# A change to a kernel

A Trainium2 kernel in Tile for eight cores. Each change is traced through the code before it is run; then its result is given, and at the end why.

## The inputs

From the reference program:

~~~python
kernel_name = 'mk_conv_preact_d1_conv_nchw512_98533f'
_drawn_inputs = setup_float32
def setup_float32(seed: int = 0):
    np.random.seed(seed)
    _w = jnp.asarray
    def _rec_inputs():
        import jax
        import jax.numpy as jnp
        _gk = jax.random.key(0)
        x = -0.000125 + 0.9999 * jax.random.normal(jax.random.fold_in(_gk, 1), (16, 512, 64, 64), jnp.float32)
        return x
    x = _rec_inputs()
    def _L0_conv_setup():
        import jax, jax.numpy as jnp
        import numpy as np
        B, C, H, W = (16, 512, 64, 64)
        D = C // 8
        key = jax.random.key(0)
        ks = jax.random.split(key, 8)
        s = 0.02
        x = jax.random.normal(ks[0], (B, C, H, W), dtype=jnp.float32)
        Wq = jax.random.normal(ks[1], (D, C), dtype=jnp.float32) * s
        bq = jnp.zeros((D,), dtype=jnp.float32)
        Wk = jax.random.normal(ks[2], (D, C), dtype=jnp.float32) * s
        bk = jnp.zeros((D,), dtype=jnp.float32)
        Wv = jax.random.normal(ks[3], (C, C), dtype=jnp.float32) * s
        bv = jnp.zeros((C,), dtype=jnp.float32)
        gamma = jnp.full((1,), 0.5, dtype=jnp.float32)
        return {'x': x, 'Wq': Wq, 'bq': bq, 'Wk': Wk, 'bk': bk, 'Wv': Wv, 'bv': bv, 'gamma': gamma}
    _L0_conv_all = _L0_conv_setup()
    _L0_conv_in = {k: v for k, v in _L0_conv_all.items() if k in ('Wq', 'bq', 'Wk', 'bk', 'Wv', 'bv', 'gamma', )}
    del _L0_conv_all
    return {
        "x": x,
        "L0_conv_Wq": _L0_conv_in["Wq"],
        "L0_conv_bq": _L0_conv_in["bq"],
        "L0_conv_Wk": _L0_conv_in["Wk"],
        "L0_conv_bk": _L0_conv_in["bk"],
        "L0_conv_Wv": _L0_conv_in["Wv"],
        "L0_conv_bv": _L0_conv_in["bv"],
        "L0_conv_gamma": _L0_conv_in["gamma"],
    }
def setup_float32(seed=0):
    import zlib
    import numpy as np
    out = dict(_drawn_inputs(seed))
    spreads = {'L0_conv_bq': (0.0, 0.1), 'L0_conv_bk': (0.0, 0.1), 'L0_conv_bv': (0.0, 0.1)}
    factors = {}
    for name, (base, spread) in spreads.items():
        noise = np.random.default_rng([zlib.crc32(name.encode()), seed]).standard_normal(out[name].shape)
        drawn = base * np.exp(spread * noise) if base else spread * noise
        out[name] = jnp.asarray(drawn.astype(out[name].dtype))
    for name, factor in factors.items():
        out[name] = (out[name] * factor).astype(out[name].dtype)
    return out
def setup_inputs():
    return {k: jnp.asarray(v).astype(jnp.bfloat16) for k, v in setup_float32(0).items()}
~~~

## The kernel

This version passes the check below.

~~~python
import numpy as np
from concourse import bass, mybir
from concourse.libnrt import logical_to_physical_core_id
from concourse.replica_groups import PhysicalAddress
from concourse.kernels.custom_comms.operand import get_peer_info
ET = mybir.EngineType
ALU = mybir.AluOpType
AF = mybir.ActivationFunctionType
AX = mybir.AxisListType
BF = mybir.dt.bfloat16
F32 = mybir.dt.float32
DEPTH = 3
AHEAD = 4
TW = 514
SGROUPS = [[0], [1], [2, 3], [4, 5], [6, 7, 8, 9], [10, 11, 12, 13, 14, 15]]
TGROUPS = [[0], [1], [2, 3], [4, 5], [6, 7], [8, 9], [10, 11], [12, 13], [14, 15]]
def input_shard_spec():
    return {"x": (None, None, ("core_a", "core_b", "hbm"), None)}
def peer(arm, r):
    tgt = logical_to_physical_core_id(
        arm.logical - arm.logical % 8 + r, arm.node_id_4, trn_type="TRN2"
    )
    return get_peer_info(arm.pa, PhysicalAddress.from_phys(tgt, node_id=arm.node_id_4))
def one_engine(mask):
    return mask & -mask
def kernel(tc, ins, outs):
    nc = tc.nc
    x, out = ins["x"], outs[0]
    xi = x[:].rearrange("b (q c) h w -> b c q (h w)", c=128)
    o = out[:].rearrange("b (q c) h w -> b c q (h w)", c=128)
    cgrp = np.arange(128)[:, None] // 16 == np.arange(8)[None, :]
    ident_d = nc.inline_tensor(np.eye(128, dtype=np.float32), name="ident_c")
    gi_d = nc.inline_tensor((cgrp / 128.0).astype(np.float32), name="gi_c")
    ge_d = nc.inline_tensor(np.ascontiguousarray(cgrp.T).astype(np.float32), name="ge_c")
    ind_d = nc.inline_tensor(np.tile(np.eye(8), (16, 1)).astype(np.float32), name="ind_c")
    with (
        tc.sbuf_pool(name="const", bufs=1) as const,
        tc.sbuf_pool(name="xp", bufs=1) as xp,
        tc.sbuf_pool(name="ringp", bufs=1) as ringp,
        tc.sbuf_pool(name="vtp", bufs=1) as vtp,
        tc.sbuf_pool(name="stp", bufs=1) as stp,
        tc.sbuf_pool(name="small", bufs=2) as small,
        tc.sbuf_pool(name="xhp", bufs=3) as xhp,
        tc.sbuf_pool(name="qp", bufs=6) as qp,
        tc.sbuf_pool(name="xtp", bufs=2) as xtp,
        tc.sbuf_pool(name="msg", bufs=1) as msg,
        tc.psum_pool(name="ptp", bufs=2) as ptp,
        tc.psum_pool(name="pk", bufs=1) as pk,
        tc.psum_pool(name="pt", bufs=1) as pt,
        tc.psum_pool(name="psm", bufs=1) as psm,
        tc.psum_pool(name="pmm", bufs=3) as pmm,
        tc.manual_schedule(),
    ):
        xs = [xp.tile([128, 4, 512], BF, name=f"x{b}") for b in range(16)]
        ring = [[ringp.tile([128, 4, 512], BF, name=f"ring{d}_{r}") for r in range(1, 8)] for d in range(DEPTH)]
        vts = [vtp.tile([128, len(g), TW], BF, name=f"vt{i}") for i, g in enumerate(TGROUPS)]
        evs = [stp.tile([8, 8, len(g) * 8], F32, name=f"ev{i}") for i, g in enumerate(SGROUPS)]
        ap1 = stp.tile([128, 16, 4], F32, name="ap1")
        ab = stp.tile([128, 16, 4, 2], F32, name="ab")
        wqT = const.tile([128, 4, 128], BF, name="wqT")
        wkT = const.tile([128, 4, 64], BF, name="wkT")
        wvT = const.tile([128, 4, 512], BF, name="wvT")
        wqk = xhp.tile([128, 4, 512], BF, name="xh")[:, 0, :]
        bq = const.tile([128, 1], F32, name="bq")
        bkb = const.tile([128, 64], F32, name="bkb")
        bv = const.tile([1, 512], BF, name="bv")
        gam = const.tile([128, 1], F32, name="gam")
        ident = const.tile([128, 128], BF, name="ident")
        gi = const.tile([128, 8], F32, name="gi")
        ge = const.tile([8, 128], F32, name="ge")
        ind = const.tile([128, 8], BF, name="ind")
        ones = const.tile([128, 1], BF, name="ones")
        wv = xhp.tile([128, 4, 512], BF, name="xh")
        def load(*bs):
            for b in bs:
                nc.sync.keepalive_nop([nc.sync.lower_ap(xs[b - 2][:])])
                nc.sync.dma_start(out=xs[b][:], in_=xi[b])
        def gate(ap):
            nc.sync.clobber_nop([nc.sync.lower_ap(ap)])
        for q in range(4):
            nc.sync.dma_start(out=xs[0][:, q, :], in_=xi[0][:, q, :])
        nc.sync.dma_start(out=xs[1][:], in_=xi[1])
        nc.gpsimd.dma_start(ident[:], ident_d[:])
        nc.gpsimd.dma_start(ind[:], ind_d[:])
        nc.scalar.dma_start(out=gi[:], in_=gi_d[:])
        nc.scalar.dma_start(out=ge[:], in_=ge_d[:])
        nc.scalar.dma_start(out=wqk[0:64, :], in_=ins["L0_conv_Wq"][:, :])
        nc.scalar.dma_start(out=wqk[64:128, :], in_=ins["L0_conv_Wk"][:, :])
        nc.gpsimd.dma_start(bkb[:], ins["L0_conv_bk"][:].rearrange("(u d) -> u d", u=1).broadcast_to([128, 64]))
        nc.vector.memset(bq[:], 0.0)
        nc.vector.memset(wqT[:], 0.0)
        nc.vector.memset(ones[:], 1.0)
        nc.gpsimd.dma_start(bq[0:64, :], ins["L0_conv_bq"][:].rearrange("(d u) -> d u", u=1))
        nc.gpsimd.dma_start(gam[:], ins["L0_conv_gamma"][:].rearrange("(d u) -> d u", u=1).broadcast_to([128, 1]))
        nc.gpsimd.dma_start(bv[:], ins["L0_conv_bv"][:].rearrange("(u c) -> u c", u=1))
        shared = [t[:] for d in ring for t in d] + [t[:] for t in vts] + [t[:] for t in evs]
        nsem = 7 * DEPTH + 3 + len(SGROUPS) + 2 * len(TGROUPS) + 48
        with tc.collective(replica_groups=[list(range(8))], sems=nsem, shared_outs=shared) as cc:
            sems = list(cc.sems)
            arrive = [[sems.pop() for r in range(7)] for d in range(DEPTH)]
            credit = [sems.pop() for _ in range(3)]
            ssem = [sems.pop() for _ in SGROUPS]
            tsem = [sems.pop() for _ in TGROUPS]
            vsem = [sems.pop() for _ in TGROUPS]
            ysent = [[sems.pop() for _ in range(2)] for _ in range(16)]
            csent = [sems.pop() for _ in range(16)]
            xh, qt, tmsg = {}, {}, {}
            def weights():
                pw = ptp.tile([128, 2, 512], BF, name="tp")
                for cb in range(4):
                    nc.tensor.transpose(pw[:, 0, cb * 128:(cb + 1) * 128], wqk[:, cb * 128:(cb + 1) * 128], ident[:])
                pv = pw[:, 0, :].rearrange("p (a b) -> p a b", a=4)
                nc.scalar.copy(wkT[:], pv[:, :, 64:128])
                nc.scalar.copy(wqT[:, :, 0:64], pv[:, :, 0:64])
            def weights_v():
                for cp in range(2):
                    pw = ptp.tile([128, 2, 512], BF, name="tp")
                    for u in range(2):
                        cb = cp * 2 + u
                        for ob in range(4):
                            nc.tensor.transpose(pw[:, u, ob * 128:(ob + 1) * 128], wv[:, ob, cb * 128:(cb + 1) * 128], ident[:])
                    nc.scalar.copy(wvT[:, cp * 2:cp * 2 + 2, :], pw[:])
            gof = {b: (i, g.index(b)) for i, g in enumerate(SGROUPS) for b in g}
            mvs = {}
            def st(b):
                i, k = gof[b]
                if k == 0:
                    mvs[i] = msg.tile([128, 6, 4, 2], F32, name="mv")
                mv = mvs[i]
                bst = small.tile([128, 4, 6], F32, name="bst")
                for cb in range(4):
                    nc.vector.bn_stats(bst[:, cb, :], xs[b][:, cb, :])
                for cb in range(4):
                    nc.vector.bn_aggr(mv[:, k, cb, :], bst[:, cb, :])
            def s_send(i):
                n = len(SGROUPS[i])
                mv = mvs[i][:, 0:n]
                sq = msg.tile([128, 6, 4], F32, name="sq")[:, 0:n]
                nc.vector.tensor_tensor(sq[:], mv[:, :, :, 0], mv[:, :, :, 0], ALU.mult)
                nc.vector.tensor_tensor(mv[:, :, :, 1], mv[:, :, :, 1], sq[:], ALU.add)
                ps = psm.tile([128, 512], F32, name="sm")
                nc.tensor.matmul(ps[0:8, 0:8 * n], gi[:], mv.rearrange("p a b c -> p (a b c)"), start=True, stop=True)
                sm = msg.tile([8, 48], F32, name="sm")[:, 0:8 * n]
                nc.vector.tensor_copy(sm[:], ps[0:8, 0:8 * n])
                inc = cc.remote_dma_broadcast_einops(evs[i][:], sm[:], remote_sem=ssem[i], repeat="R p f -> S p R f")
                cc.wait_inc(ssem[i], inc, acquire=[evs[i][:]])
            def stage_a(i):
                g = SGROUPS[i]
                n = len(g)
                red = msg.tile([8, 48], F32, name="red")[:, 0:8 * n]
                nc.vector.tensor_reduce(red[:], evs[i][:].rearrange("p r f -> p f r"), AX.X, ALU.add)
                ps = psm.tile([128, 512], F32, name="sm")
                nc.tensor.matmul(ps[:, 0:8 * n], ge[:], red[:], start=True, stop=True)
                st = msg.tile([128, 6, 4, 2], F32, name="st")[:, 0:n]
                nc.vector.tensor_copy(st[:].rearrange("p a b c -> p (a b c)"), ps[:, 0:8 * n])
                av = ab[:, g[0]:g[0] + n]
                var = msg.tile([128, 6, 4], F32, name="var")[:, 0:n]
                nc.vector.tensor_tensor(var[:], st[:, :, :, 0], st[:, :, :, 0], ALU.mult)
                nc.vector.tensor_tensor(var[:], st[:, :, :, 1], var[:], ALU.subtract)
                nc.vector.tensor_scalar(var[:], var[:], 0.0, 1e-5, ALU.max, ALU.add)
                nc.scalar.activation(var[:], var[:], AF.Sqrt)
                nc.vector.reciprocal(av[:, :, :, 0], var[:])
                nc.vector.scalar_tensor_tensor(av[:, :, :, 1], st[:, :, :, 0], -1.0, av[:, :, :, 0], ALU.mult, ALU.mult)
                nc.vector.tensor_scalar(ap1[:, g[0]:g[0] + n], av[:, :, :, 0], 1.0, None, ALU.add)
            tof = {b: (i, g.index(b)) for i, g in enumerate(TGROUPS) for b in g}
            kps, kts, xTs = {}, {}, {}
            def xh_(b):
                h = xh[b] = xhp.tile([128, 4, 512], BF, name="xh")
                for cb in range(4):
                    nc.vector.tensor_scalar(h[:, cb, :], xs[b][:, cb, :], ab[:, b, cb, 0:1], ab[:, b, cb, 1:2], ALU.mult, ALU.add)
            def kt_(b):
                h = xh[b]
                kp = kps[b] = pk.tile([128, 4 * 64 + 1], F32, name="kp")
                for j in range(4):
                    for cb in range(4):
                        nc.tensor.matmul(kp[:, j * 64:(j + 1) * 64], h[:, cb, j * 128:(j + 1) * 128], wkT[:, cb, :], start=cb == 0, stop=cb == 3)
                kt = kts[b] = xtp.tile([128, 4, 64], BF, name="kt")
                nc.vector.tensor_tensor(
                    kt[:], kp[:, 0:256].rearrange("p (a b) -> p a b", a=4),
                    bkb[:].rearrange("p (u d) -> p u d", u=1).broadcast_to([128, 4, 64]), ALU.add)
            def tr_(b):
                h = xh[b]
                xTs[b] = []
                for p in range(2):
                    xps = ptp.tile([128, 2, 512], BF, name="tp")
                    for u in range(2):
                        j = p * 2 + u
                        for cb in range(4):
                            nc.tensor.transpose(xps[:, u, cb * 128:(cb + 1) * 128], h[:, cb, j * 128:(j + 1) * 128], ident[:])
                    t = xtp.tile([128, 2, 512], BF, name="xT")
                    nc.scalar.copy(t[:], xps[:])
                    xTs[b].append(t)
            tms = {}
            def tt_(b):
                i, k = tof[b]
                if k == 0:
                    tms[i] = small.tile([64, 2, TW], BF, name="tm")
                tm, kp, kt, xT = tms[i], kps[b], kts[b], xTs[b]
                tp = pt.tile([64, 512], F32, name="tp")
                for j in range(4):
                    nc.tensor.matmul(kp[0:64, 256:257], kt[:, j, :], ones[:], start=j == 0, stop=j == 3)
                for j in range(4):
                    nc.tensor.matmul(tp[:], kt[:, j, :], xT[j // 2][:, j % 2, :], start=j == 0, stop=j == 3)
                nc.scalar.copy(tm[:, k, 512:514], kp[0:64, 256:257].broadcast_to([64, 2]))
                nc.scalar.copy(tm[:, k, 0:512], tp[:])
            def t_send(i):
                n = len(TGROUPS[i])
                inc = cc.remote_dma_broadcast_einops(
                    vts[i][64:128].rearrange("p a b -> p (a b)"), tms[i][:, 0:n, :].rearrange("p a b -> p (a b)"),
                    remote_sem=tsem[i], rearrange="R (S p) f -> S (R p) f")
                cc.wait_inc(tsem[i], inc, acquire=[vts[i][64:128].rearrange("p a b -> p (a b)")])
            def uq_(b):
                ps = pmm.tile([128, 512], F32, name="mm")
                for cb in range(4):
                    nc.tensor.matmul(ps[:], wqT[:, cb, :], xh[b][:, cb, :], start=cb == 0, stop=cb == 3)
                qt[b] = qp.tile([128, 512], BF, name="qt")
                nc.scalar.activation(qt[b][:], ps[:], AF.Identity, bias=bq[:, 0:1])
                for cb in range(4):
                    nc.scalar.activation(xs[b][:, cb, :], xs[b][:, cb, :], AF.Identity, bias=ab[:, b, cb, 1:2], scale=ap1[:, b, cb:cb + 1])
            def stage_v(i):
                g = TGROUPS[i]
                n = len(g)
                vt = vts[i]
                ps = psm.tile([128, 512], F32, name="sm")
                for k in range(n):
                    for cb in range(4):
                        c0 = k * 32 + cb * 8
                        nc.tensor.matmul(ps[:, c0:c0 + 8], vt[64:128, k, cb * 128:(cb + 1) * 128], ind[64:128, :], start=True, stop=True)
                    nc.tensor.matmul(ps[0:1, 256 + k * 8:264 + k * 8], vt[64:128, k, 512:513], ind[64:128, :], start=True, stop=True)
                to = small.tile([128, 2, 4, 8], BF, name="to")
                ks = small.tile([1, 16], BF, name="ks")
                nc.vector.tensor_copy(to[:, 0:n].rearrange("p a b c -> p (a b c)"), ps[:, 0:n * 32])
                nc.vector.tensor_copy(ks[:, 0:n * 8], ps[0:1, 256:256 + n * 8])
                vm = msg.tile([8, 2, TW], BF, name="vm")
                nc.vector.memset(vm[:, :, 512:514], 0.0)
                for k in range(n):
                    vp = pmm.tile([128, 512], F32, name="mm")
                    for cb in range(4):
                        nc.tensor.matmul(vp[0:8, :], to[:, k, cb, :], wvT[:, cb, :], start=cb == 0, stop=False)
                    nc.tensor.matmul(vp[0:8, :], ks[:, k * 8:(k + 1) * 8], bv[:], start=False, stop=True)
                    nc.scalar.activation(vm[:, k, 0:512], vp[0:8, :], AF.Copy, scale=gam[0:8, 0:1])
                inc = cc.remote_dma_broadcast_einops(
                    vt[0:64].rearrange("p a b -> p (a b)"), vm[:, 0:n, :].rearrange("p a b -> p (a b)"),
                    remote_sem=vsem[i], repeat="R p f -> S (R p) f")
                cc.wait_inc(vsem[i], inc, acquire=[vt[0:64].rearrange("p a b -> p (a b)")])
                return vm
            def stage_y(i):
                for k, b in enumerate(TGROUPS[i]):
                    for cb in range(4):
                        ps = pmm.tile([128, 512], F32, name="mm")
                        nc.tensor.matmul(ps[:], vts[i][:, k, cb * 128:(cb + 1) * 128], qt[b][:], start=True, stop=True)
                        nc.vector.tensor_tensor(xs[b][:, cb, :], xs[b][:, cb, :], ps[:], ALU.add)
            stored_of = {}
            def send(b):
                slots = ring[b % DEPTH]
                sem = arrive[b % DEPTH]
                for arm in tc.SwitchCoreId([ET.Pool, ET.SP], n=256):
                    rank = arm.logical % 8
                    if rank:
                        p = peer(arm, 0)
                        mask = p.peer_dma_mask
                        done = ysent[b][mask.bit_count() // 16]
                        if b >= DEPTH:
                            cc.wait_inc(credit[b % 3], 1, block_collective=True)
                        cc.remote_dma(
                            slots[rank - 1][:], xs[b][:], remote_sem=sem[rank - 1], local_sem=done,
                            pid=p.peer_pid, routing_id=p.peer_routing_id, dma_engine_mask=mask,
                        )
                        cc.wait_inc(done, mask.bit_count(), acquire_for_writing=[xs[b][:]])
                        continue
                    cc.wait_entry_barrier(synchronizes=[])
                    stored = stored_of.setdefault(arm.logical, [])
                    for r in range(8):
                        src = slots[r - 1] if r else xs[b]
                        if r:
                            cc.wait_inc(sem[r - 1], peer(arm, r).peer_dma_mask.bit_count(), acquire=[src[:]])
                        if len(stored) >= AHEAD:
                            gate(stored[-AHEAD][:])
                        nc.sync.dma_start(out=o[b][:, :, r * 512:(r + 1) * 512], in_=src[:])
                        stored.append(src)
                    old = b - DEPTH + 1
                    if old >= 0 and old + DEPTH < 16:
                        for r in range(1, 8):
                            p = peer(arm, r)
                            cc.remote_sem_update(
                                credit[(old + DEPTH) % 3], pid=p.peer_pid, routing_id=p.peer_routing_id,
                                dma_engine_mask=one_engine(p.peer_dma_mask), release=[ring[old % DEPTH][r - 1][:]],
                                local_sem=csent[b],
                            )
                        cc.wait_inc(csent[b], 7, acquire_for_writing=[ones[:]])
            def sends(i):
                for b in TGROUPS[i]:
                    send(b)
            def t_all(i):
                for b in TGROUPS[i]:
                    xh_(b)
                for b in TGROUPS[i]:
                    kt_(b)
                    tr_(b)
                    tt_(b)
                t_send(i)
            st(0)
            s_send(0)
            nc.sync.keepalive_nop([nc.sync.lower_ap(evs[0][:])])
            nc.sync.dma_start(out=wv[:], in_=ins["L0_conv_Wv"][:, :].rearrange("(q o) c -> o q c", o=128))
            load(*range(2, 10))
            weights()
            st(1)
            s_send(1)
            stage_a(0)
            t_all(0)
            stage_a(1)
            xh_(1)
            uq_(0)
            kt_(1)
            tr_(1)
            st(2)
            weights_v()
            stage_v(0)
            tt_(1)
            t_send(1)
            st(3)
            s_send(2)
            stage_y(0)
            sends(0)
            load(10, 11)
            uq_(1)
            stage_v(1)
            stage_a(2)
            t_all(2)
            stage_y(1)
            sends(1)
            load(12, 13, 14, 15)
            uq_(2)
            uq_(3)
            st(4)
            st(5)
            s_send(3)
            last = len(TGROUPS) - 1
            for i in range(2, last + 1):
                stage_v(i)
                if i in (2, 3, 5):
                    stage_a({2: 3, 3: 4, 5: 5}[i])
                if i < last:
                    t_all(i + 1)
                    for b in TGROUPS[i + 1]:
                        uq_(b)
                stage_y(i)
                sends(i)
                for b in {2: (6, 7, 8, 9), 3: (10, 11, 12), 4: (13, 14, 15)}.get(i, ()):
                    st(b)
                if i in (2, 4):
                    s_send({2: 4, 4: 5}[i])
~~~

## The check

Each version is built for the chip and then run in the instruction-level simulator with its race detector on. The run must end, and the outputs must be finite and agree with the reference within bounds. A version can fail by a data race, a semaphore race, a deadlock, NaN or inf, wrong values, a read of memory that it has not written, or a refusal by the build. The simulator fills memory that was never written with NaN and refuses most reads of bytes that still belong to an earlier tile. Tile gives a tile its slot at its first write; tiles of one tag take their slots in the order in which the code first writes them, while other ready work may be reordered; a deadlock over slots is found when the kernel is built.

## Change 1, to the kernel above

~~~diff
--- before.py
+++ after.py
@@ -32,6 +32,11 @@
     ident_d = nc.inline_tensor(np.eye(128, dtype=np.float32), name="ident_c")
     gi_d = nc.inline_tensor((cgrp / 128.0).astype(np.float32), name="gi_c")
     ge_d = nc.inline_tensor(np.ascontiguousarray(cgrp.T).astype(np.float32), name="ge_c")
+    sel_np = np.zeros((64, 2, 8, 2, 8), dtype=np.float32)
+    for d in range(64):
+        for k in range(2):
+            sel_np[d, k, d // 8, k, d % 8] = 1.0
+    sel_d = nc.inline_tensor(sel_np.reshape(64, 2, 128), name="sel_c")
     ind_d = nc.inline_tensor(np.tile(np.eye(8), (16, 1)).astype(np.float32), name="ind_c")
     with (
         tc.sbuf_pool(name="const", bufs=1) as const,
@@ -41,8 +46,9 @@
         tc.sbuf_pool(name="stp", bufs=1) as stp,
         tc.sbuf_pool(name="small", bufs=2) as small,
         tc.sbuf_pool(name="xhp", bufs=3) as xhp,
-        tc.sbuf_pool(name="qp", bufs=6) as qp,
-        tc.sbuf_pool(name="xtp", bufs=2) as xtp,
+        tc.sbuf_pool(name="qp", bufs=4) as qp,
+        tc.sbuf_pool(name="ktp", bufs=2) as ktp,
+        tc.sbuf_pool(name="xtp", bufs=4) as xtp,
         tc.sbuf_pool(name="msg", bufs=1) as msg,
         tc.psum_pool(name="ptp", bufs=2) as ptp,
         tc.psum_pool(name="pk", bufs=1) as pk,
@@ -53,15 +59,16 @@
     ):
         xs = [xp.tile([128, 4, 512], BF, name=f"x{b}") for b in range(16)]
         ring = [[ringp.tile([128, 4, 512], BF, name=f"ring{d}_{r}") for r in range(1, 8)] for d in range(DEPTH)]
-        vts = [vtp.tile([128, len(g), TW], BF, name=f"vt{i}") for i, g in enumerate(TGROUPS)]
+        vks = [vtp.tile([128, 512], BF, name=f"vt{i}") for i in range(len(TGROUPS))]
+        trs = [vtp.tile([64, 2, TW], BF, name=f"tr{i}") for i in range(3)]
         evs = [stp.tile([8, 8, len(g) * 8], F32, name=f"ev{i}") for i, g in enumerate(SGROUPS)]
         ap1 = stp.tile([128, 16, 4], F32, name="ap1")
         ab = stp.tile([128, 16, 4, 2], F32, name="ab")
-        wqT = const.tile([128, 4, 128], BF, name="wqT")
+        wqT = const.tile([128, 2, 4, 128], BF, name="wqT")
         wkT = const.tile([128, 4, 64], BF, name="wkT")
         wvT = const.tile([128, 4, 512], BF, name="wvT")
         wqk = xhp.tile([128, 4, 512], BF, name="xh")[:, 0, :]
-        bq = const.tile([128, 1], F32, name="bq")
+        bq = const.tile([128, 2], F32, name="bq")
         bkb = const.tile([128, 64], F32, name="bkb")
         bv = const.tile([1, 512], BF, name="bv")
         gam = const.tile([128, 1], F32, name="gam")
@@ -87,13 +94,16 @@
         nc.scalar.dma_start(out=wqk[0:64, :], in_=ins["L0_conv_Wq"][:, :])
         nc.scalar.dma_start(out=wqk[64:128, :], in_=ins["L0_conv_Wk"][:, :])
         nc.gpsimd.dma_start(bkb[:], ins["L0_conv_bk"][:].rearrange("(u d) -> u d", u=1).broadcast_to([128, 64]))
-        nc.vector.memset(bq[:], 0.0)
         nc.vector.memset(wqT[:], 0.0)
         nc.vector.memset(ones[:], 1.0)
-        nc.gpsimd.dma_start(bq[0:64, :], ins["L0_conv_bq"][:].rearrange("(d u) -> d u", u=1))
+        bqs = const.tile([64, 1], F32, name="bqs")
+        bqh = const.tile([64, 2], BF, name="bqh")
+        sel = const.tile([64, 2, 128], BF, name="sel")
+        nc.gpsimd.dma_start(sel[:], sel_d[:])
+        nc.gpsimd.dma_start(bqs[:], ins["L0_conv_bq"][:].rearrange("(d u) -> d u", u=1))
         nc.gpsimd.dma_start(gam[:], ins["L0_conv_gamma"][:].rearrange("(d u) -> d u", u=1).broadcast_to([128, 1]))
         nc.gpsimd.dma_start(bv[:], ins["L0_conv_bv"][:].rearrange("(u c) -> u c", u=1))
-        shared = [t[:] for d in ring for t in d] + [t[:] for t in vts] + [t[:] for t in evs]
+        shared = [t[:] for d in ring for t in d] + [t[:] for t in vks] + [t[:] for t in trs] + [t[:] for t in evs]
         nsem = 7 * DEPTH + 3 + len(SGROUPS) + 2 * len(TGROUPS) + 48
         with tc.collective(replica_groups=[list(range(8))], sems=nsem, shared_outs=shared) as cc:
             sems = list(cc.sems)
@@ -111,7 +121,18 @@
                     nc.tensor.transpose(pw[:, 0, cb * 128:(cb + 1) * 128], wqk[:, cb * 128:(cb + 1) * 128], ident[:])
                 pv = pw[:, 0, :].rearrange("p (a b) -> p a b", a=4)
                 nc.scalar.copy(wkT[:], pv[:, :, 64:128])
-                nc.scalar.copy(wqT[:, :, 0:64], pv[:, :, 0:64])
+                for k in range(2):
+                    for cb in range(4):
+                        nc.vector.tensor_copy(
+                            wqT[:, k, cb].rearrange("p (r k e) -> p r k e", r=8, k=2)[:, :, k, :],
+                            pv[:, cb, 0:64].rearrange("p (r e) -> p r e", r=8))
+                nc.vector.tensor_copy(bqh[:, 0:1], bqs[:])
+                nc.vector.tensor_tensor(bqh[:, 1:2], bqs[:], bqh[:, 0:1], ALU.subtract)
+                pb = psm.tile([128, 512], F32, name="sm")
+                for k in range(2):
+                    for u in range(2):
+                        nc.tensor.matmul(pb[:, k:k + 1], sel[:, k, :], bqh[:, u:u + 1], start=u == 0, stop=u == 1)
+                nc.vector.tensor_copy(bq[:], pb[:, 0:2])
             def weights_v():
                 for cp in range(2):
                     pw = ptp.tile([128, 2, 512], BF, name="tp")
@@ -170,13 +191,16 @@
                     nc.vector.tensor_scalar(h[:, cb, :], xs[b][:, cb, :], ab[:, b, cb, 0:1], ab[:, b, cb, 1:2], ALU.mult, ALU.add)
             def kt_(b):
                 h = xh[b]
-                kp = kps[b] = pk.tile([128, 4 * 64 + 1], F32, name="kp")
+                i, k = tof[b]
+                if k == 0:
+                    kps[i] = pk.tile([128, 2, 256], F32, name="kp")
+                kp = kps[i][:, k, :]
                 for j in range(4):
                     for cb in range(4):
                         nc.tensor.matmul(kp[:, j * 64:(j + 1) * 64], h[:, cb, j * 128:(j + 1) * 128], wkT[:, cb, :], start=cb == 0, stop=cb == 3)
-                kt = kts[b] = xtp.tile([128, 4, 64], BF, name="kt")
+                kt = kts[b] = ktp.tile([128, 4, 64], BF, name="kt")
                 nc.vector.tensor_tensor(
-                    kt[:], kp[:, 0:256].rearrange("p (a b) -> p a b", a=4),
+                    kt[:], kp.rearrange("p (a b) -> p a b", a=4),
                     bkb[:].rearrange("p (u d) -> p u d", u=1).broadcast_to([128, 4, 64]), ALU.add)
             def tr_(b):
                 h = xh[b]
@@ -195,61 +219,64 @@
                 i, k = tof[b]
                 if k == 0:
                     tms[i] = small.tile([64, 2, TW], BF, name="tm")
-                tm, kp, kt, xT = tms[i], kps[b], kts[b], xTs[b]
+                tm, kt, xT = tms[i], kts[b], xTs[b]
                 tp = pt.tile([64, 512], F32, name="tp")
+                kp = psm.tile([128, 512], F32, name="sm")
                 for j in range(4):
-                    nc.tensor.matmul(kp[0:64, 256:257], kt[:, j, :], ones[:], start=j == 0, stop=j == 3)
+                    nc.tensor.matmul(kp[0:64, 0:1], kt[:, j, :], ones[:], start=j == 0, stop=j == 3)
                 for j in range(4):
                     nc.tensor.matmul(tp[:], kt[:, j, :], xT[j // 2][:, j % 2, :], start=j == 0, stop=j == 3)
-                nc.scalar.copy(tm[:, k, 512:514], kp[0:64, 256:257].broadcast_to([64, 2]))
+                nc.scalar.copy(tm[:, k, 512:514], kp[0:64, 0:1].broadcast_to([64, 2]))
                 nc.scalar.copy(tm[:, k, 0:512], tp[:])
             def t_send(i):
                 n = len(TGROUPS[i])
                 inc = cc.remote_dma_broadcast_einops(
-                    vts[i][64:128].rearrange("p a b -> p (a b)"), tms[i][:, 0:n, :].rearrange("p a b -> p (a b)"),
+                    trs[i % 3][:, 0:n, :].rearrange("p a b -> p (a b)"), tms[i][:, 0:n, :].rearrange("p a b -> p (a b)"),
                     remote_sem=tsem[i], rearrange="R (S p) f -> S (R p) f")
-                cc.wait_inc(tsem[i], inc, acquire=[vts[i][64:128].rearrange("p a b -> p (a b)")])
-            def uq_(b):
+                cc.wait_inc(tsem[i], inc, acquire=[trs[i % 3][:, 0:n, :].rearrange("p a b -> p (a b)")])
+            def q_(b):
+                k = tof[b][1]
                 ps = pmm.tile([128, 512], F32, name="mm")
                 for cb in range(4):
-                    nc.tensor.matmul(ps[:], wqT[:, cb, :], xh[b][:, cb, :], start=cb == 0, stop=cb == 3)
+                    nc.tensor.matmul(ps[:], wqT[:, k, cb, :], xh[b][:, cb, :], start=cb == 0, stop=cb == 3)
                 qt[b] = qp.tile([128, 512], BF, name="qt")
-                nc.scalar.activation(qt[b][:], ps[:], AF.Identity, bias=bq[:, 0:1])
+                nc.scalar.activation(qt[b][:], ps[:], AF.Identity, bias=bq[:, k:k + 1])
+            def u_(b):
                 for cb in range(4):
                     nc.scalar.activation(xs[b][:, cb, :], xs[b][:, cb, :], AF.Identity, bias=ab[:, b, cb, 1:2], scale=ap1[:, b, cb:cb + 1])
-            def stage_v(i):
-                g = TGROUPS[i]
-                n = len(g)
-                vt = vts[i]
+            tos, kss = {}, {}
+            def v1_(i):
+                n = len(TGROUPS[i])
+                tr = trs[i % 3]
                 ps = psm.tile([128, 512], F32, name="sm")
                 for k in range(n):
                     for cb in range(4):
-                        c0 = k * 32 + cb * 8
-                        nc.tensor.matmul(ps[:, c0:c0 + 8], vt[64:128, k, cb * 128:(cb + 1) * 128], ind[64:128, :], start=True, stop=True)
-                    nc.tensor.matmul(ps[0:1, 256 + k * 8:264 + k * 8], vt[64:128, k, 512:513], ind[64:128, :], start=True, stop=True)
-                to = small.tile([128, 2, 4, 8], BF, name="to")
-                ks = small.tile([1, 16], BF, name="ks")
-                nc.vector.tensor_copy(to[:, 0:n].rearrange("p a b c -> p (a b c)"), ps[:, 0:n * 32])
+                        c0 = cb * 16 + k * 8
+                        nc.tensor.matmul(ps[:, c0:c0 + 8], tr[:, k, cb * 128:(cb + 1) * 128], ind[0:64, :], start=True, stop=True)
+                    nc.tensor.matmul(ps[0:1, 256 + k * 8:264 + k * 8], tr[:, k, 512:513], ind[0:64, :], start=True, stop=True)
+                to = tos[i] = small.tile([128, 4, 2, 8], BF, name="to")
+                ks = kss[i] = small.tile([1, 16], BF, name="ks")
+                if n == 1:
+                    nc.vector.memset(to[:], 0.0)
+                    nc.vector.memset(ks[:], 0.0)
+                nc.vector.tensor_copy(to[:, :, 0:n, :], ps[:, 0:64].rearrange("p (a b c) -> p a b c", a=4, b=2)[:, :, 0:n, :])
                 nc.vector.tensor_copy(ks[:, 0:n * 8], ps[0:1, 256:256 + n * 8])
-                vm = msg.tile([8, 2, TW], BF, name="vm")
-                nc.vector.memset(vm[:, :, 512:514], 0.0)
-                for k in range(n):
-                    vp = pmm.tile([128, 512], F32, name="mm")
-                    for cb in range(4):
-                        nc.tensor.matmul(vp[0:8, :], to[:, k, cb, :], wvT[:, cb, :], start=cb == 0, stop=False)
-                    nc.tensor.matmul(vp[0:8, :], ks[:, k * 8:(k + 1) * 8], bv[:], start=False, stop=True)
-                    nc.scalar.activation(vm[:, k, 0:512], vp[0:8, :], AF.Copy, scale=gam[0:8, 0:1])
-                inc = cc.remote_dma_broadcast_einops(
-                    vt[0:64].rearrange("p a b -> p (a b)"), vm[:, 0:n, :].rearrange("p a b -> p (a b)"),
-                    remote_sem=vsem[i], repeat="R p f -> S (R p) f")
-                cc.wait_inc(vsem[i], inc, acquire=[vt[0:64].rearrange("p a b -> p (a b)")])
-                return vm
-            def stage_y(i):
-                for k, b in enumerate(TGROUPS[i]):
-                    for cb in range(4):
-                        ps = pmm.tile([128, 512], F32, name="mm")
-                        nc.tensor.matmul(ps[:], vts[i][:, k, cb * 128:(cb + 1) * 128], qt[b][:], start=True, stop=True)
-                        nc.vector.tensor_tensor(xs[b][:, cb, :], xs[b][:, cb, :], ps[:], ALU.add)
+            def v2_(i):
+                to, ks = tos[i], kss[i]
+                vp = pmm.tile([128, 512], F32, name="mm")
+                for cb in range(4):
+                    nc.tensor.matmul(vp[0:16, :], to[:, cb].rearrange("p a b -> p (a b)"), wvT[:, cb, :], start=cb == 0, stop=False)
+                nc.tensor.matmul(vp[0:16, :], ks[:], bv[:], start=False, stop=True)
+                vm = msg.tile([16, 512], BF, name="vm")
+                nc.scalar.activation(vm[:], vp[0:16, :], AF.Copy, scale=gam[0:16, 0:1])
+                inc = cc.remote_dma_broadcast_einops(vks[i][:], vm[:], remote_sem=vsem[i], repeat="R p f -> S (R p) f")
+                cc.wait_inc(vsem[i], inc, acquire=[vks[i][:]])
+            def y_(b):
+                i = tof[b][0]
+                for cb in range(4):
+                    ps = pmm.tile([128, 512], F32, name="mm")
+                    nc.tensor.matmul(ps[:], vks[i][:, cb * 128:(cb + 1) * 128], qt[b][:], start=True, stop=True)
+                    nc.vector.tensor_tensor(xs[b][:, cb, :], xs[b][:, cb, :], ps[:], ALU.add)
             stored_of = {}
             def send(b):
                 slots = ring[b % DEPTH]
@@ -288,17 +315,6 @@
                                 local_sem=csent[b],
                             )
                         cc.wait_inc(csent[b], 7, acquire_for_writing=[ones[:]])
-            def sends(i):
-                for b in TGROUPS[i]:
-                    send(b)
-            def t_all(i):
-                for b in TGROUPS[i]:
-                    xh_(b)
-                for b in TGROUPS[i]:
-                    kt_(b)
-                    tr_(b)
-                    tt_(b)
-                t_send(i)
             st(0)
             s_send(0)
             nc.sync.keepalive_nop([nc.sync.lower_ap(evs[0][:])])
@@ -308,46 +324,81 @@
             st(1)
             s_send(1)
             stage_a(0)
-            t_all(0)
+            xh_(0)
+            kt_(0)
+            tr_(0)
+            tt_(0)
+            t_send(0)
+            st(2)
+            weights_v()
             stage_a(1)
             xh_(1)
-            uq_(0)
+            q_(0)
+            v1_(0)
+            v2_(0)
+            u_(0)
             kt_(1)
             tr_(1)
-            st(2)
-            weights_v()
-            stage_v(0)
             tt_(1)
             t_send(1)
             st(3)
+            y_(0)
+            send(0)
+            load(10, 11)
             s_send(2)
-            stage_y(0)
-            sends(0)
-            load(10, 11)
-            uq_(1)
-            stage_v(1)
+            q_(1)
+            v1_(1)
+            v2_(1)
+            u_(1)
             stage_a(2)
-            t_all(2)
-            stage_y(1)
-            sends(1)
+            xh_(2)
+            kt_(2)
+            tr_(2)
+            xh_(3)
+            y_(1)
+            send(1)
             load(12, 13, 14, 15)
-            uq_(2)
-            uq_(3)
+            kt_(3)
+            tr_(3)
+            tt_(2)
+            tt_(3)
+            t_send(2)
+            q_(2)
+            q_(3)
             st(4)
+            u_(2)
             st(5)
+            u_(3)
             s_send(3)
             last = len(TGROUPS) - 1
             for i in range(2, last + 1):
-                stage_v(i)
+                g = TGROUPS[i]
+                v1_(i)
+                v2_(i)
                 if i in (2, 3, 5):
                     stage_a({2: 3, 3: 4, 5: 5}[i])
                 if i < last:
-                    t_all(i + 1)
-                    for b in TGROUPS[i + 1]:
-                        uq_(b)
-                stage_y(i)
-                sends(i)
-                for b in {2: (6, 7, 8, 9), 3: (10, 11, 12), 4: (13, 14, 15)}.get(i, ()):
-                    st(b)
+                    n = TGROUPS[i + 1]
+                    for b in n:
+                        xh_(b)
+                    for b in n:
+                        kt_(b)
+                    for b in n:
+                        tr_(b)
+                    for b in n:
+                        tt_(b)
+                    t_send(i + 1)
+                more = {2: (6, 7, 8, 9), 3: (10, 11, 12), 4: (13, 14, 15)}.get(i, ())
+                h = len(more) // 2
+                for k, b in enumerate(g):
+                    y_(b)
+                    send(b)
+                    for m in (more[h:] if k else more[:h]):
+                        st(m)
+                if i < last:
+                    for b in n:
+                        q_(b)
+                    for b in n:
+                        u_(b)
                 if i in (2, 4):
                     s_send({2: 4, 4: 5}[i])
~~~

### Trace

1. The hunks, in order.
- `sel_np`/`sel_d`: a new DRAM constant [64, 2, 128].
- Pools: `qp` 6→4, new `ktp` with 2, `xtp` 2→4.
- `vts` becomes nine `vks` [128, 512] and three `trs` [64, 2, 514]. `wqT` doubles, `bq` becomes [128, 2].
- New `bqs`, `bqh`, `sel`; the memset of `bq` is removed; `shared` is updated.
- `weights` scatters `wqT` and builds `bq` through an `sm` PSUM tile.
- `kp` becomes one bank per group. The key sum moves to tag `sm`.
- `t_send` targets `trs[i % 3]`.
- `uq_` splits into `q_` and `u_`, `stage_v` into `v1_` and `v2_`, and `stage_y` becomes `y_`.
- `sends` and `t_all` are removed and the main order is rewritten.

2. Index layout of the packed pair. `wqT[:, k, cb]` viewed as (r k e) is written at k, so d = 8r+e lands on partition 16r+8k+e. `sel_np[d, k, d // 8, k, d % 8]` gives the same place. The sender's `vm` row is 8k+e, and "R p f -> S (R p) f" puts it at 16R+8k+e. The three agree. Partitions of the other batch hold zero in `qt`, because `wqT` is memset and `sel` is zero there, so one matmul over 128 rows gives one batch's product. For n == 1 the memsets of `to` and `ks` make rows 8–15 of `vm` zero. No NaN enters.

3. `bq` without its memset: who writes it? `pb[:, 0:2]` receives two closed groups: k=0 with u=0 start and u=1 stop, then k=1. The second start clears bits only after the first group ended, and the data stays. `tensor_copy(bq[:], pb[:, 0:2])` writes all 128 partitions before `q_(0)`. `bqh[:, 0:1]` is written before the subtract reads it. The split into high and low parts is finite.

4. `ind[0:64, :]` against `tr`: `ind` row p is p % 8, and `tr` row is 8R+p, so the sum over R is right at base partition 0. Both matmul operands now start at 0. `c0 = cb*16 + k*8` matches the (a=4, b=2, c=8) view, and columns 256–271 hold the key sums. Only 0:n is read, so no unwritten PSUM is taken.

5. Reuse of `trs[i % 3]` with no credit: can a peer overwrite group 0's rows with group 3 before `v1_(0)` has read them? A peer's `t_send(3)` ships `tms[3]`, produced from its matmuls in loop trip i=2. `y_(0)` comes earlier on that TensorE queue and reads `vks[0]`, acquired by `cc.wait_inc(vsem[i], inc, acquire=[vks[i][:]])`. The full count needs every core's `v2_(0)`, which reads `to` and `ks`, which come from all of `v1_(0)`. The Trainium skill's TensorE page says matmuls start and complete in program order, so the chain holds. For i=3, `t_send(4)` follows `y_(1)`; for i=7, `t_send(8)` follows `y_(10)` and `y_(11)`, group 5 having been processed at trip 5. Closed by the `vsem` chain.

6. PSUM: `ptp` 2 banks, `pk` 1 ([128, 2, 256] fp32 is 2048 bytes), `pt` 1, `psm` 1, `pmm` 3, total 8. The new `sm` use in `tt_` is freed by the ScalarE copy before the next `sm` user. In `kps[i]` group k=1 starts after k=0's groups have stopped, and Tile orders the VectorE read of k=0 against the writes.

7. Slots that could lock. `xh` tag: wqk, wv, xh0, xh1 (wqk's slot), xh2 (wv's, after `weights_v`), xh3 (xh0's, after `q_(0)`), xh4 (xh1's, after `q_(1)`), and xh5 in trip 2 after `q_(2)`. `qt` with 4: qt4 needs `y_(0)`, and qt6 at the end of trip 3 needs `y_(2)`; both are earlier. `xT` with 4: both batches' two tiles are held until `tt_`. `kt` with 2: kt4 and kt5 follow `tt_(2)` and `tt_(3)`. No cycle appears.

8. Order of statistics. `s_send(3)` precedes `stage_a(3)` at i=2. Batches 6–9 are done in trip 2 and used at i=3. Batches 10–15 are done by trip 4 and `stage_a(5)` runs at i=5, before group 6. `u_(b)` follows `xh_(b)` and precedes `y_(b)` throughout; the last pair gets it at i=7. `send` keeps its waits, credits and barrier.

9. SBUF space per partition, since the pools are nearly full. Each tile is padded to 32 bytes, taking the sum over tags times bufs.
Before:
- `xs` 65536, ring 86016, `vts` 2·1056+7·2080 = 16672, `evs` 4096, `ap1`+`ab` 768.
- const: 1024+512+4096+256+1024+256+512+5·32 = 7840.
- `xh` 12288, `qt` 6144, `kt` 1024, `xT` 4096.
- msg: 960+2080 = 3040. small: 2·(96+2080+128+32) = 4672.
- Total 212192.

After:
- `vks` 9216, `trs` 6240.
- const: 7840+1024 (`wqT`) +32+32+512 (`sel` is 2·128·2 bytes) = 9440.
- `qt` 4096, `kt` 1024, `xT` 8192, msg 960+1024 = 1984, small 4672.
- Sum: 151552+15456+4096+768+9440+12288+4096+1024+8192+1984+4672 = 213568.

10. Against the limit: the Trainium skill's SBUF page gives 224 KiB active less a 16 KiB descriptor scratch, about 208 KiB, or 212992 bytes. The old total lies 800 below it. The new total lies 576 above it. Is padding the cause? Unpadded, the new total is 213294, still 302 above. No pool closes early, since all of them sit in one `with`, and a tile with fewer partitions still takes its bytes on all 128. The savings in `qt` (2048), `vts` (1216) and `vm` (1056) do not cover `xT` (4096), `wqT` (1024) and the new constants (576).

11. Operand legality: the `sel` load casts fp32 to bf16 from the GPSIMD queue, which the DMA page allows. `to[:, cb]` flattened is contiguous at 16 columns. No operand fault appears.

12. Weighing: layout, ordering and slots close. The riskiest new access is the remote write into `trs[i % 3]`, closed by the `vsem` acquire before `y_`. The space sum exceeds the stated usable size, though that figure is approximate. If it binds, the build stops for lack of SBUF before anything runs, on every schedule. The forecast is a refusal by the build, with a pass as the alternative.

Verdict before the run: the build refuses it (chance of passing: 40 in 100).

### Result

The version was refused by the build.

~~~text
ValueError: Not enough space for pool "msg" with 1.9375 kb per partition, max_allocated=0 in MemoryType.SB. There was 1.21875 kb per partition left
Pool allocated at kernel.py:63
~~~

## Trying a fix

Steps 9 and 10 found this fault: `msg` needs its counted 1984 bytes (1.9375 kb), but 1248 (1.21875 kb) remain. The shortage is 736, against 576 in step 10, so the build's limit lies 160 bytes lower. Dropping one `trs` tile frees 2080 bytes.

~~~diff
--- before.py
+++ after.py
@@ -61,5 +61,5 @@
         ring = [[ringp.tile([128, 4, 512], BF, name=f"ring{d}_{r}") for r in range(1, 8)] for d in range(DEPTH)]
         vks = [vtp.tile([128, 512], BF, name=f"vt{i}") for i in range(len(TGROUPS))]
-        trs = [vtp.tile([64, 2, TW], BF, name=f"tr{i}") for i in range(3)]
+        trs = [vtp.tile([64, 2, TW], BF, name=f"tr{i}") for i in range(2)]
         evs = [stp.tile([8, 8, len(g) * 8], F32, name=f"ev{i}") for i, g in enumerate(SGROUPS)]
         ap1 = stp.tile([128, 16, 4], F32, name="ap1")
@@ -232,7 +232,7 @@
                 n = len(TGROUPS[i])
                 inc = cc.remote_dma_broadcast_einops(
-                    trs[i % 3][:, 0:n, :].rearrange("p a b -> p (a b)"), tms[i][:, 0:n, :].rearrange("p a b -> p (a b)"),
+                    trs[i % 2][:, 0:n, :].rearrange("p a b -> p (a b)"), tms[i][:, 0:n, :].rearrange("p a b -> p (a b)"),
                     remote_sem=tsem[i], rearrange="R (S p) f -> S (R p) f")
-                cc.wait_inc(tsem[i], inc, acquire=[trs[i % 3][:, 0:n, :].rearrange("p a b -> p (a b)")])
+                cc.wait_inc(tsem[i], inc, acquire=[trs[i % 2][:, 0:n, :].rearrange("p a b -> p (a b)")])
             def q_(b):
                 k = tof[b][1]
@@ -248,5 +248,5 @@
             def v1_(i):
                 n = len(TGROUPS[i])
-                tr = trs[i % 3]
+                tr = trs[i % 2]
                 ps = psm.tile([128, 512], F32, name="sm")
                 for k in range(n):
~~~

With 3328 bytes left before `msg`, its 1984 fit with 1344 spare. The new risk is earlier reuse of `trs`. Every `tt_` of group i+2 follows `y_` of group i on TensorE, and that `y_` awaits all eight cores' `v2_(i)`, hence their reads in `v1_(i)`. This holds for group 2 in the opening order and later in the loop. A second fault hidden by the refusal is the larger remaining risk. Chance of passing: 77 in 100.

The patched version passed the check.

The run confirms that the pools now fit and that no second fault stood behind the refusal; the patched version was not run on a chip. The patch cures the fault, since it really gives the space back. It gives up one spare `trs` tile, so each receive buffer is reused one group earlier, behind the same `y_` chain. Another place to save is `sel`, which could lie in the unused columns of the tile behind `wqk`, but its 512 bytes alone would not cover the 736 that were short.

## Why change 1 failed

The deciding rule is that all SBUF pools open in one `with` must fit together in one partition. It comes from the build's message, and the Trainium skill's SBUF page gives nearly the same limit. The kernel before the change was protected only by its smaller sum, 212192 bytes. The net growth of 1376 bytes used that up. The printed lines do not explain the 160 bytes between the page's figure and the build's.

On a chip. The build refuses this version, so no program exists and nothing reaches a chip.

The trace in hindsight. The forecast was right. Steps 9 and 10 decided it, by the sum per pool and its comparison with the usable size, and both sums hold on a recount. The build's limit was a little tighter than the page's "about 208 KiB", the one figure that step 12 took as approximate, and the result settles its doubt whether the limit binds. The layout, the PSUM banks and the slot orders of steps 2 to 8 were not run in this version. The patched version passed with those lines unchanged but for the number of `trs` tiles. The reuse argument of step 5 carries over to two tiles: `tt_(4)` and `tt_(5)` come after `y_(1)`, so group 3 may overwrite group 1, and `tt_(6)` and `tt_(7)` come after `y_(2)` and `y_(3)`, so group 4 may overwrite group 2.

To carry over. When a change to a kernel with nearly full SBUF trades pool depths and tile sizes, add up every pool in bytes per partition with bufs and padding, and compare with about 208 KiB. Here a net growth of 1376 bytes, from a start 800 below that figure, was enough for a refusal.
